# A change to a kernel

A Trainium2 kernel in raw Bass. Each change is traced through the code before it is run; then its result is given, and at the end why.

## The inputs

From the reference program:

~~~python
kernel_name = 'mk_macaron_d2_jaxref_r8_38a9f0'
~~~

The reference program's inputs, by name, type and shape:

~~~text
L0_attn_x: float32 [4, 512, 128]
L0_attn_w_attn: float32 [256, 128]
L0_attn_b_attn: float32 [256]
L0_attn_w_k2: float32 [128, 128]
L0_attn_b_k2: float32 [128]
L0_attn_w_proj: float32 [128, 128]
L0_attn_b_proj: float32 [128]
L0_ffn_W1: float32 [512, 128]
L0_ffn_b1: float32 [512]
L0_ffn_W2: float32 [128, 512]
L0_ffn_b2: float32 [128]
L1_attn_W_attn: float32 [128, 384]
L1_attn_b_attn: float32 [384]
L1_attn_W_proj: float32 [128, 128]
L1_attn_b_proj: float32 [128]
L1_ffn_Wr: float32 [128, 8]
L1_ffn_W1: float32 [8, 128, 512]
L1_ffn_W2: float32 [8, 512, 128]
~~~

## The kernel

This version passes the check below. Parts that the changes do not touch are left out, as marked.

~~~python
from contextlib import ExitStack
import numpy as np
import concourse.bass as bass
from concourse import mybir
F32 = mybir.dt.float32
F32R = mybir.dt.float32r
BF16 = mybir.dt.bfloat16
I32 = mybir.dt.int32
ALU = mybir.AluOpType
ACT = mybir.ActivationFunctionType
AX = mybir.AxisListType
P = 128
D = 128
B, T = 4, 512
NT = T // P
H, HD = 16, 8
HL = 4
NS = H // HL
VW = 32
FF = 512
NF = FF // P
E, CAP = 8, B * T // 8
LG = 256
FE = 512
NG = CAP // P
NTOK = B * T
LN_EPS = 1e-5
DEN_EPS = 1e-6
SCALE = 1.0 / np.sqrt(HD)
MA_SCALE = SCALE * 0.02
NPAIR = NT * (NT + 1) // 2
# ... lines 32 to 34 left out
def constants():
    p = np.arange(P)[:, None]
    f = np.arange(P)[None, :]
    parts = {
# ... lines 39 to 47 left out
        "down": np.broadcast_to(np.tile(np.arange(E, 0, -1.0), NT), (P, NT * E)),
        "slot_base": np.broadcast_to(np.tile(CAP * np.arange(E), NT), (P, NT * E)),
# ... lines 50 to 58 left out
var_eps rstd normed xt_mm xt_ready ffn_h ffn_act ffn_out ffn_base ffn_x x_in
qkv_mm proj_evac split_hi split_lo q_kept k_kept q_stacked k_stacked ma_q ma_k1 ma_k2 ma_k ma_hi ma_lo
mq_kept mk_kept mq_stacked mk_stacked ka_t_mm ka_tok v_aug smax_mm smax_red max_red max_t max_t_evac
max_rows st_mm exp_done pv_mm y_evac y_t rcp y_norm v_next err err_pad ma_mm ma_masked kv_mm kv_evac
ym_mm yar_mm yar_evac y_sum proj_mm attn_base attn_x x_kept
# ... lines 64 to 70 stand in the diff
          l1_w, l1_bv, l1_wp, l1_bp, wr, mw1, mw2, consts, out):
    ctx = ExitStack()
    with ctx:
        def sb(name, shape, dt=F32):
            return ctx.enter_context(nc.sbuf_tensor("sb_" + name, shape, dt))
# ... lines 76 to 80 left out
        pair = [psum(f"pair{i}", [P, 2, 512]) for i in range(2)]
        accum = [psum(f"accum{i}", [P, 512]) for i in range(2)]
        turn = [psum(f"turn{i}", [P, 512]) for i in range(2)]
# ... lines 84 to 88 left out
        def const(name):
            a, b = CONST_COLS[name]
            return cst[:, a:b]
        ident = const("ident")
# ... lines 93 to 103 left out
        l1w = sb("l1w", [P, 3 * D])
        l1wp = sb("l1wp", [P, D])
        wr_sb = sb("wr", [P, E])
        cols = sb("cols", [P, NF + 6])
        rows = sb("rows", [P, 4, D])
        x0 = sb("x0", [P, NT, D])
        x1 = sb("x1", [P, NT, D])
        x_base = sb("x_base", [P, NT, D])
        xa = sb("xa", [P, NT, D])
        xb = sb("xb", [P, NT, D])
        xn = [sb(f"xn{i}", [P, NT, D]) for i in range(3)]
        xnT = sb("xnT", [P, T])
        h_act = sb("h_act", [P, NF, T])
# ... lines 117 to 120 left out
        qf = sb("qf", [P, T])
        kf = sb("kf", [P, T])
        tmp = sb("tmp", [P, T])
        yT = sb("yT", [P, T])
        qs = sb("qs", [P, 2, T], F32R)
        ks = sb("ks", [P, 2, T], F32R)
        qaf = sb("qaf", [P, T])
        kaf = sb("kaf", [P, T])
        ka_tok = sb("ka_tok", [P, NT, D])
        with nc.sbuf_tensor("sb_k_pad", [P, H, T], F32R) as k_pad:
# ... lines 131 to 136 left out
        v_aug = sb("v_aug", [P, NT, H, VW])
        e_pad = sb("e_pad", [P, NT, H, VW])
        v_next = sb("v_next", [P, NT, D])
        err = v_next
        work = sb("work", [P, 4, 2, 512])
        y_ar = sb("y_ar", [P, NT, D])
        y_tmp = [sb(f"y_tmp{i}", [P, T]) for i in range(2)]
        kv = sb("kv", [P, NT - 1, D])
        kv1 = v_next[:].rearrange("p t d -> p (t d)")
# ... lines 146 to 148 left out
        rcp = sb("rcp", [P, NT * H])
        r8 = [sb(f"r8_{i}", [P, NT, E]) for i in range(6)]
        r1 = [sb(f"r1_{i}", [P, NT]) for i in range(9)]
        onehot_bf = sb("onehot_bf", [P, NT, E], BF16)
        carry = sb("carry", [P, E])
        spare = sb("spare", [P, NT])
# ... lines 155 to 160 stand in the diff
        yg = spent[:, 2:NT, NG * D:2 * NG * D].rearrange("p n (g d) -> p n g d", d=D)
        def dram(name, shape):
            return nc.dram_tensor(name, shape, F32, kind="Internal").ap()
        q_scr = dram("q_scr", [H, 4, HD, T])
# ... lines 165 to 176 left out
        def stk_rows(buf, hl, n):
            return buf[VW * hl:VW * hl + n].bitcast(F32)
        def bc(ap, n):
            return ap.unsqueeze(1).broadcast_to([P, n, ap.shape[1]])
# ... lines 181 to 187 stand in the diff
        block = ctx.enter_context(nc.Block())
        @block.sync
        def _(sp):
# ... lines 191 to 210 left out
            for hl in range(HL):
                r = VW * hl + 3 * HD
                dst = k_pad[r:r + 1].rearrange("r (s h) t -> r s h t", s=NS)[:, :, hl, :].bitcast(F32)
# ... lines 214 to 261 left out
                sp.dma_start(tile_rows(x_scr, b), xb[:]).then_inc(s["x_kept"], 16)
# ... lines 263 to 273 left out
            def experts(m):
                sp.wait_ge(s["scattered"], 16 * NT * B * (m + 1))
                for e in range(E):
# ... lines 277 to 279 left out
                    src = xe_scr[e * CAP:(e + 1) * CAP].rearrange("(g p) d -> p g d", p=P)
                    sp.dma_start(xg[:, n % 4], src).then_inc(xg_loaded[n % 4], 16)
# ... lines 282 to 284 left out
                answer(m, E - 1)
            def answer(m, e):
                n = E * m + e
                sp.wait_ge(s["ye_evac"], n + 1)
# ... lines 289 to 309 stand in the diff
                sp.wait_ge(s["x_kept"], 32 * B + 16)
                sp.dma_start(xa[:], tile_rows(x_scr, b)).then_inc(s["x_back"], 16)
                hold(sp, s["mixed"], NT * (B + b) + NT)
                sp.dma_start(tile_rows(out, b), xb[:]).then_inc(s["out_done"], 16)
# ... lines 314 to 317 left out
            sp.wait_ge(s["scattered"], 16 * NT * B * 2)
        @block.gpsimd
        def _(pool):
# ... lines 321 to 336 left out
            def rsqrt(r):
                hold(pool, s["moments"], NT * r + NT)
                pool.tensor_scalar(ve[:], mv[:, :, 1], LN_EPS, None, ALU.add).then_inc(s["var_eps"], 1)
                pool.wait_ge(s["var_eps"], r + 1)
                pool.tensor_tensor(rstd[:], ve[:], const("minus_half"), ALU.pow).then_inc(s["rstd"], 1)
            def add_bias(r, x, row, done):
                pool.wait_ge(s["normed"], NT * r + NT)
                pool.tensor_tensor(x[:], x[:], bc(rows[:, row, :], NT), ALU.add).then_inc(done, 1)
            def low(n, full, parts, sem, value):
                pool.wait_ge(sem, value)
                pool.tensor_tensor(parts[:, 1, :], full[:], parts[:, 0, :].bitcast(F32), ALU.subtract).then_inc(n, 1)
            def scatter(r):
                hold(pool, s["rank_j"], r + 1)
                pool.wait_ge(s["pad_zero"], 80)
                for t in range(NT):
                    pool.indirect_dma_start(xe_scr, bass.IndirectOffsetOnAxis(ap=slot[:, t:t + 1], axis=0),
                                            xn[2][:, t, :], None).then_inc(s["scattered"], 16)
            def gather(r, ready):
                for kept in ye_kept:
                    pool.wait_ge(kept, ready)
# ... lines 357 to 368 stand in the diff
                pool.tensor_copy(v_aug[:].rearrange("p t h v -> p (t h) v")[:, :, 0:HD],
                                 xn[1][:].rearrange("p t (h d) -> p (t h) d", d=HD)).then_inc(s["v_aug"], 1)
            def features(b):
# ... lines 372 to 386 stand in the diff
                rsqrt(2 * f)
                add_bias(2 * f, xa, 0, s["ffn_base"])
                if ahead:
# ... lines 390 to 418 stand in the diff
        def _(act):
            def xt(r):
                act.wait_ge(s["xt_mm"], r + 1)
                act.copy(xnT[:], turn[1][:]).then_inc(s["xt_ready"], 1)
            def gelu(f, fb, banks):
                act.wait_ge(s["ffn_h"], NF * f + fb + 1)
                act.activation(h_act[:, fb, :], banks[fb % len(banks)][:], ACT.Gelu,
                               bias=cols[:, fb:fb + 1]).then_inc(s["ffn_act"], 1)
            def router_exp(r):
                act.wait_ge(s["lg_sub"], r + 1)
                act.activation(r8[1][:], r8[0][:], ACT.Exp).then_inc(s["lg_exp"], 1)
            act.wait_ge(s["bias_prep"], 4)
            def front(step, b):
# ... lines 432 to 448 left out
            def features(b):
                act.wait_ge(s["ma_q"], b + 1)
                act.wait_ge(s["q_kept"], 48 * b + 48)
                act.copy(qs[:, 0, :], qaf[:]).then_inc(s["ma_hi"], 1)
                act.wait_ge(s["ma_k"], b + 1)
                act.wait_ge(s["k_kept"], 48 * b + 48)
                act.copy(ks[:, 0, :], kaf[:]).then_inc(s["ma_hi"], 1)
                act.wait_ge(s["ka_t_mm"], b + 1)
                act.copy(ka_tok[:].rearrange("p t d -> p (t d)"), turn[0][:]).then_inc(s["ka_tok"], 1)
# ... lines 458 to 491 left out
            act.wait_ge(s["scattered"], 16 * NT * B)
            def relu_experts(m):
                for e in range(E):
                    n = E * m + e
                    act.wait_ge(s["xg_t"], n + 1)
                    act.copy(y_tmp[n % 2][:, 0:CAP], turn[n % 2][:, 0:CAP]).then_inc(s["xg_evac"], 1)
# ... lines 498 to 525 stand in the diff
            dve.sem_inc(s["x_kept"], 16)
            dve.sem_inc(s["out_done"], 16)
            dve.wait_ge(s["loaded"], 16 * LOADS)
            w2_flat = w2[:].rearrange("p f d -> p (f d)")
            for i, w in enumerate((w1[:], w2_flat)):
                dve.tensor_reduce(wst[:, i:i + 1], w, AX.X, ALU.add, apply_absolute_value=True).then_inc(s["w_abs"], 1)
            dve.wait_ge(s["w_sum"], 1)
            dve.tensor_scalar(wst[:, 2:4], turn[0][:, 0:2], 1.0 / (FF * D), 1e-8, ALU.mult, ALU.max).then_inc(s["w_scale"], 1)
            dve.wait_ge(s["w_scale"], 1)
            dve.tensor_scalar(wst[:, 4:6], wst[:, 2:4], 0.5, None, ALU.mult).then_inc(s["w_half"], 1)
            dve.tensor_scalar(wst[:, 6:8], wst[:, 2:4], -0.5, None, ALU.mult).then_inc(s["w_half"], 1)
# ... lines 537 to 546 left out
            def moments(r, x):
                for t in range(NT):
                    dve.bn_stats(stats[:, t, :], x[:, t, :]).then_inc(s["stats"], 1)
                hold(dve, s["stats"], NT * r + NT)
                for t in range(NT):
                    dve.bn_aggr(mv[:, t, :], stats[:, t, :]).then_inc(s["moments"], 1)
            def normalise(r, x, dst):
                dve.wait_ge(s["rstd"], r + 1)
                for t in range(NT):
                    dve.tensor_scalar(dst[:, t, :], x[:, t, :], mv[:, t, 0:1], rstd[:, t:t + 1],
                                      ALU.subtract, ALU.mult).then_inc(s["normed"], 1)
            def norm(r, x, dst):
                moments(r, x)
                normalise(r, x, dst)
            def flat(a):
                return a[:].rearrange("p t d -> p (t d)")
# ... lines 563 to 568 left out
            def route(r, b):
# ... lines 570 to 612 left out
                dve.tensor_copy(slot_all[:, bass.ds(b * NT, NT)], slot[:]).then_inc(s["rank_i"], 1)
                dve.tensor_scalar(spare[:], spare[:], float(T), None, ALU.add).then_inc(s["rank_b"], 1)
# ... lines 615 to 619 left out
            def front_mid(b):
                f = ffn_of_front(b)
                ffn_x(f, x0, x1)
                moments(2 * f + 1, x1)
# ... lines 624 to 632 stand in the diff
                dve.reciprocal(kaf[:], tmp[:]).then_inc(s["ma_k"], 1)
            def maxima(b, first, last):
                for n in range(first, last):
                    hs, i = n // (NPAIR // 2), 2 * (n % (NPAIR // 2))
# ... lines 637 to 660 left out
            def batch(b, ahead):
# ... lines 662 to 669 left out
                if ahead:
                    dve.wait_ge(s["v_next"], 32 * b + 32)
                    normalise(2 * ffn_of_front(b + 1) + 1, x1, xn[1])
                answers_out(b, 2)
                if ahead:
                    split_hi(b + 1, 0)
                answers_divide(b, 2)
                if ahead:
# ... lines 678 to 683 stand in the diff
                        dve.wait_ge(s["ym_mm"], NT * b + (n - 4) // 2 + 1)
                    dve.tensor_tensor(work[:, n % 4].rearrange("p a (h q) -> p (a h) q", h=HL),
                                      pair[n % 2][:].rearrange("p a (h q) -> p (a h) q", h=HL),
                                      bc(const("key_before"), 2 * HL), ALU.mult).then_inc(s["ma_masked"], 1)
                    if n % 2 == 1 and n // 2 < NT - 1:
                        dve.wait_ge(s["kv_mm"], (NT - 1) * b + n // 2 + 1)
                        dve.tensor_tensor(kv[:, n // 2, :], turn[0][:, 0:D], const("same_head"), ALU.mult).then_inc(s["kv_evac"], 1)
                dve.wait_ge(s["ym_mm"], NT * b + NT)
                dve.wait_ge(s["yar_evac"], b + 1)
                dve.scalar_tensor_tensor(out=yT[:], in0=accum[0][:], scalar=SCALE, in1=y_tmp[0][:],
                                         op0=ALU.mult, op1=ALU.add).then_inc(s["y_sum"], 1)
                if ahead:
                    maxima(b + 1, 0, 1)
                f = ffn_of_tail(b)
                dve.wait_ge(s["proj_mm"], b + 1)
                dve.wait_ge(s["attn_base"], b + 1)
                dve.tensor_tensor(flat(xa), accum[1][:], flat(x_base), ALU.add).then_inc(s["attn_x"], 1)
# ... lines 701 to 707 stand in the diff
                dve.wait_ge(s["x_kept"], 16 * b + 16)
                ffn_x(f, xa, xb)
                moments(2 * f + 1, xb)
                if ahead:
                    maxima(b + 1, 12, 13)
                else:
                    dve.wait_ge(s["scattered"], 16 * NT * b)
# ... lines 715 to 718 left out
                route(b, b)
            front_in(0)
            front_mid(0)
# ... lines 722 to 728 stand in the diff
                batch(b, True)
            batch(B - 1, False)
            def relu_experts(m):
                for e in range(E):
                    n = E * m + e
                    dve.wait_ge(s["h_mm"], n + 1)
                    dve.tensor_scalar(work[:, n % 2, 1, :], pair[n % 2][:, 1, :], 0.0, None, ALU.max).then_inc(s["h_relu_v"], 1)
                    dve.wait_ge(s["ye_mm"], n + 1)
# ... lines 737 to 800 stand in the diff
                return pe.matmul(dst, lhsT, rhs, start=start, stop=stop, skip_group_check=True)
            def tile(a, t):
                return a[:, t * P:(t + 1) * P]
            def turn_tiles(dst, src):
# ... lines 805 to 807 left out
            def xt(r, x):
                pe.wait_ge(s["normed"], NT * r + NT)
                turn_tiles(turn[1], x).then_inc(s["xt_mm"], 1)
# ... lines 811 to 824 left out
            def route(r, ln):
                pe.wait_ge(s["xt_ready"], ln + 1)
                for t in range(NT):
                    last = mm(accum[0][:, LG + t * E:LG + (t + 1) * E], tile(xnT, t), wr_sb[:])
                last.then_inc(s["lg_mm"], 1)
                pe.wait_ge(s["top_onehot"], r + 1)
                for t in range(NT):
                    dst = accum[0][:, t * E:(t + 1) * E]
                    mm(dst, before_bf[:], onehot_bf[:, t, :], stop=t == 0)
                    for before in range(t):
                        mm(dst, ones_bf[:], onehot_bf[:, before, :], start=False, stop=before == t - 1)
                for t in range(NT):
                    last = mm(accum[0][:, NT * E:NT * E + E], ones_bf[:], onehot_bf[:, t, :], start=t == 0, stop=t == NT - 1)
                last.then_inc(s["rank_mm"], 1)
                pe.wait_ge(s["rank_c"], 2 * r + 2)
# ... lines 840 to 843 left out
            def front(step, b):
# ... lines 845 to 851 left out
                elif step == 7:
                    pe.wait_ge(s["xt_ready"], 2 * f + 2)
                    mm(accum[1][:], tile(wqk, 0), xnT[:]).then_inc(s["qkv_mm"], 1)
                elif step == 8:
                    mm(turn[1][:], tile(wqk, 1), xnT[:]).then_inc(s["qkv_mm"], 1)
# ... lines 857 to 863 stand in the diff
                last.then_inc(s["ka_t_mm"], 1)
            pairs = [(qt, kt) for qt in range(NT) for kt in range(qt + 1)]
            def max_scores(b, first, last_n):
# ... lines 867 to 869 left out
                for n in range(first, last_n):
                    hs, i = n // (NPAIR // 2), 2 * (n % (NPAIR // 2))
                    if n >= 2:
                        pe.wait_ge(s["smax_red"], NS * NPAIR // 2 * b + n - 1)
                    for a in range(2):
                        qt, kt = pairs[i + a]
                        dst = pair[n % 2][:, a, :]
# ... lines 877 to 886 left out
            def batch(b, ahead):
                def scores(n):
                    hs, kt = n // NT, n % NT
                    w = T - P * kt
                    for pr in range(2):
                        u = 2 * n + pr
                        if u >= 2:
                            pe.wait_ge(s["exp_done"], 2 * NS * NT * b + u - 1)
                        for a in range(2):
                            dst = pair[u % 2][:, a, :]
                            mm(dst[:, 0:w], tile(k_pad[:, HL * hs + 2 * pr + a, :], kt), q_stk[:, hs, kt * P:T], stop=False)
                            last = mm(dst[:, 0:P], ident_bf[:], add_k_bf[:], start=False)
                        last.then_inc(s["st_mm"], 1)
                def answers(n):
                    hs, kt = n // NT, n % NT
                    w = T - P * kt
                    pe.wait_ge(s["exp_done"], 2 * NS * NT * b + 2 * n + 2)
                    if kt == 0 and hs >= 1:
                        pe.wait_ge(s["y_evac"], NS * b + hs)
                    for hl in range(HL):
                        last = mm(accum[0][VW * hl:VW * hl + VW, kt * P:T], v_aug[:, kt, HL * hs + hl, :],
                                  work[:, 2 * (n % 2) + hl // 2, hl % 2, 0:w], start=kt == 0, stop=kt == NT - 1)
                    last.then_inc(s["pv_mm"], 1)
# ... lines 910 to 928 left out
                def ma_scores(t):
                    for pr in range(2):
# ... lines 931 to 933 left out
                        for a in range(2):
                            hs = 2 * pr + a
# ... lines 936 to 938 left out
                def ma_answers(t):
                    dst = tile(accum[0], t)
# ... lines 941 to 944 left out
                    for hl in range(HL):
                        for hs in range(NS):
                            last = mm(accum[0][VW * hs:VW * hs + VW, t * P:(t + 1) * P], e_pad[:, t, HL * hs + hl, :],
                                      tile(work[:, (2 * t + hs // 2) % 4, hs % 2, :], hl),
                                      start=t == 0 and hl == 0, stop=hl == HL - 1)
                    last.then_inc(s["ym_mm"], 1)
                pe.wait_ge(s["mq_stacked"], 64 * b + 64)
# ... lines 952 to 959 stand in the diff
                        if t:
                            pe.wait_ge(s["kv_evac"], (NT - 1) * b + t)
                        mm(turn[0][:, 0:D], ka_tok[:, t, :], err[:, t, :], start=t == 0, stop=True).then_inc(s["kv_mm"], 1)
# ... lines 963 to 966 left out
                turn_tiles(turn[1], y_ar).then_inc(s["yar_mm"], 1)
# ... lines 968 to 970 left out
                for t in range(NT):
                    last = mm(tile(accum[1], t), tile(yT, t), wp[:])
# ... lines 973 to 979 stand in the diff
                    pe.wait_ge(s["ka_tok"], b + 2)
                for i in range(NF + 1):
                    ffn_step(f, i, TAIL_BANKS)
                    if ahead:
                        max_scores(b + 1, 4 + 2 * i, 6 + 2 * i)
                xt(2 * f + 1, xn[2])
                if ahead:
                    max_scores(b + 1, 14, NS * NPAIR // 2)
                    max_turn(b + 1)
# ... lines 989 to 995 stand in the diff
            max_turn(0)
            with pe.Fori(0, B - 1) as b:
                batch(b, True)
            batch(B - 1, False)
            def experts(m):
# ... lines 1001 to 1027 left out
                for e in range(E):
                    if e + 1 < E:
                        up(e + 1)
# ... lines 1031 to 1054 stand in the diff
                            pe.wait_ge(s["l1_masked"], 2 * NT * b + n - 1)
                        for a in range(2):
                            hs = 2 * pr + a
# ... lines 1058 to 1064 stand in the diff
                        pe.wait_ge(s["l1_yev"], NT * b + t)
                    for hs in range(NS):
                        if t:
                            mm(tile(accum[0], hs), tile(kv1, hs), tile(qaf, t), stop=False)
                        for hl in range(HL):
# ... lines 1070 to 1096 stand in the diff
    import concourse.bacc as _bacc
    from concourse import mybir as _mybir
# ... lines 1099 to 1123 left out
~~~

## The check

Each version is built for the chip and then run in the instruction-level simulator with its race detector on. The run must end, and the outputs must be finite and agree with the reference within bounds. A version can fail by a data race, a semaphore race, a deadlock, NaN or inf, wrong values, a read of memory that it has not written, or a refusal by the build. The simulator fills memory that was never written with NaN and refuses most reads of bytes that still belong to an earlier tile.

## Change 1, to the kernel above

~~~diff
--- before.py
+++ after.py
@@ -64,7 +64,7 @@
 lg_mm lg_max lg_sub lg_exp top_eq top_cand top_max top_onehot top_sum top_p rank_mm rank_a rank_b rank_c
 rank_d rank_e rank_f rank_g rank_h rank_i rank_j scattered
 xg0 xg1 xg2 xg3 xg_t xg_evac h_mm h_relu_a h_relu_v ye_mm ye_evac ye_kept0 ye_kept1
-gate_in idx_in gathered x_back mixed l1_mm l1_relu l1_min l1_exp l1_feat l1_hi l1_lo l1_v
+gate_in idx_in gathered x_back mixed l1_mm l1_relu l1_min l1_exp l1_feat l1_hi l1_lo l1_v l1_vaug l1_qaf
 l1_kt l1_ktok l1_qkept l1_kkept l1_qstk l1_kstk l1_s l1_masked l1_kv l1_kvev l1_y l1_yev l1_yt l1_den l1_rcp l1_yn
 l1_y1t l1_y1ev l1_out l1_base l1_x out_done consts_bf bias_prep""".split()
 def build(nc, x_in, bias_cols, w_attn_t, w_k2_t, w_proj_t, b_proj, w1_t, w2_t, b2,
@@ -155,6 +155,8 @@
         slot = sb("slot", [P, NT], I32)
         slot_all = sb("slot_all", [P, NTOK // P], I32)
         gate_all = sb("gate_all", [P, NTOK // P])
+        slot_in = sb("slot_in", [P, NT], I32)
+        q_feat, v_new = h_act[:, 0, :], h_act[:, 1, :]
         spent = e_pad[:].rearrange("p t h v -> p t (h v)")
         xg = spent[:, :, 0:NG * D].rearrange("p n (g d) -> p n g d", d=D)
         ye = spent[:, 0:2, NG * D:2 * NG * D].rearrange("p n (g d) -> p n g d", d=D)
@@ -181,7 +183,11 @@
         def ffn_of_front(b):
             return 0 if isinstance(b, int) and b == 0 else 2 * b - 1
         def ffn_of_tail(b):
-            return 2 * B - 1 if isinstance(b, int) else 2 * b + 2
+            return 2 * B - 1 if isinstance(b, int) and b == B - 1 else 2 * b + 2
+        def norm_of_entry(b):
+            return 4 * B + ffn_of_front(b)
+        def norm_of_exit(b):
+            return 4 * B + ffn_of_tail(b)
         def hold(eng, sem, value):
             eng.wait_ge(sem, value)
             eng.sem_inc(s["held"], 1)
@@ -289,21 +295,32 @@
                 dst = ye_scr[e * CAP:(e + 1) * CAP].rearrange("(g p) d -> p g d", p=P)
                 sp.dma_start(dst, ye[:, n % 2]).then_inc(ye_kept[n % 2], 16)
             experts(0)
-            with sp.Fori(0, B) as b:
-                sp.wait_ge(s["x_kept"], 16 * B + 16)
+            def x_in_again(b):
                 sp.dma_start(xa[:], tile_rows(x_scr, b)).then_inc(s["x_back"], 16)
-                sp.wait_ge(s["l1_lo"], 2 * b + 1)
+            def stack_l1(b):
+                hold(sp, s["l1_lo"], 2 * b + 1)
                 stack(qs, mq_scr, s["l1_qkept"], (0, 1, 0))
-                sp.wait_ge(s["l1_lo"], 2 * b + 2)
+                hold(sp, s["l1_lo"], 2 * b + 2)
                 stack(ks, mk_scr, s["l1_kkept"], (0, 0, 1))
-                sp.wait_ge(s["l1_qkept"], 48 * b + 48)
+                hold(sp, s["l1_qkept"], 48 * b + 48)
+                if not (isinstance(b, int) and b == 0):
+                    hold(sp, s["l1_s"], 2 * NT * b)
                 for hl in range(HL):
                     sp.dma_start(pad_rows(qa_pad, hl, 24), heads(mq_scr, hl)).then_inc(s["l1_qstk"], 16)
-                sp.wait_ge(s["l1_kkept"], 48 * b + 48)
+                hold(sp, s["l1_kkept"], 48 * b + 48)
                 for hl in range(HL):
                     sp.dma_start(stk_rows(ka_stk, hl, 24), heads(mk_scr, hl)).then_inc(s["l1_kstk"], 16)
+            def x_out_again(b):
                 hold(sp, s["l1_x"], b + 1)
                 sp.dma_start(tile_rows(x_scr, b), xb[:]).then_inc(s["x_kept"], 16)
+            sp.wait_ge(s["x_kept"], 16 * B + 16)
+            x_in_again(0)
+            stack_l1(0)
+            with sp.Fori(0, B - 1) as b:
+                x_in_again(b + 1)
+                stack_l1(b + 1)
+                x_out_again(b)
+            x_out_again(B - 1)
             experts(1)
             with sp.Fori(0, B) as b:
                 sp.wait_ge(s["mixed"], NT * (B + b))
@@ -357,12 +374,14 @@
                 hold(pool, s["idx_in"], r + 1)
                 for t in range(NT):
                     pool.indirect_dma_start(yg[:, t // 2, t % 2, :], None, ye_scr,
-                                            bass.IndirectOffsetOnAxis(ap=slot[:, t:t + 1], axis=0)).then_inc(s["gathered"], 16)
-            def front(b):
+                                            bass.IndirectOffsetOnAxis(ap=slot_in[:, t:t + 1], axis=0)).then_inc(s["gathered"], 16)
+            def front_first(b):
                 f = ffn_of_front(b)
                 rsqrt(2 * f)
                 add_bias(2 * f, x0, 0, s["ffn_base"])
-                rsqrt(2 * f + 1)
+            def front_second(b):
+                rsqrt(2 * ffn_of_front(b) + 1)
+            def front_third(b):
                 low(s["split_lo"], qf, qs, s["split_hi"], 2 * b + 1)
                 low(s["split_lo"], kf, ks, s["split_hi"], 2 * b + 2)
             def values(b):
@@ -372,15 +391,16 @@
                 low(s["split_lo"], qaf, qs, s["ma_hi"], 2 * b + 1)
                 low(s["split_lo"], kaf, ks, s["ma_hi"], 2 * b + 2)
                 pool.tensor_tensor(x_base[:], x1[:], bc(rows[:, 1, :], NT), ALU.add).then_inc(s["attn_base"], 1)
+            def errors(b, hs):
+                pool.wait_ge(s["y_norm"], NS * b + hs + 1)
+                if hs == 0:
+                    pool.wait_ge(s["v_next"], 32 * b + 32)
+                value, answer = (a[:].rearrange("p t (s h d) -> p s t h d", s=NS, h=HL)[:, hs] for a in (v_next, y_ar))
+                blocks = e_pad[:].rearrange("p t (s h) v -> p s t (h v)", s=NS)[:, hs]
+                dst = bass.AP(e_pad, blocks.offset, [blocks.ap[0], blocks.ap[1], [VW + HD, HL], [1, HD]])
+                pool.tensor_tensor(dst, value, answer, ALU.subtract).then_inc(s["err_pad"], 1)
+                pool.tensor_tensor(value, value, answer, ALU.subtract).then_inc(s["err"], 1)
             def tail(b, ahead):
-                hold(pool, s["y_norm"], NS * b + NS)
-                pool.wait_ge(s["v_next"], 32 * b + 32)
-                pool.tensor_tensor(err[:], v_next[:], y_ar[:], ALU.subtract).then_inc(s["err"], 1)
-                hold(pool, s["err"], b + 1)
-                for hl in range(HL):
-                    dst = e_pad[:].rearrange("p t (s h) v -> p h (t s) v", s=NS)[:, hl, :, HD * hl:HD * hl + HD]
-                    src = err[:].rearrange("p t (s h d) -> p h (t s) d", s=NS, h=HL)[:, hl]
-                    pool.tensor_copy(dst, src).then_inc(s["err_pad"], 1)
                 if ahead:
                     values(b + 1)
                 f = ffn_of_tail(b)
@@ -390,29 +410,55 @@
                     features(b + 1)
                 rsqrt(2 * f + 1)
                 scatter(b)
-            front(0)
+            front_first(0)
+            front_second(0)
+            front_third(0)
             pool.wait_ge(s["zeroed"], 9)
             values(0)
             features(0)
             with pool.Fori(0, B - 1) as b:
-                front(b + 1)
+                front_first(b + 1)
+                errors(b, 0)
+                errors(b, 1)
+                front_second(b + 1)
+                errors(b, 2)
+                front_third(b + 1)
+                errors(b, 3)
                 tail(b, True)
+            for hs in range(NS):
+                errors(B - 1, hs)
             tail(B - 1, False)
             pool.wait_ge(s["rank_b"], 2 * B)
             pool.memset(carry[:], 0.0).then_inc(s["zeroed"], 1)
             pool.tensor_copy(spare[:], const("spare_slot")).then_inc(s["zeroed"], 1)
-            with pool.Fori(0, B) as b:
+            def enter(b):
                 gather(b, 8 * E)
-                rsqrt(4 * B + 2 * b)
-                add_bias(4 * B + 2 * b, xb, 3, s["l1_base"])
+                rsqrt(norm_of_entry(b))
                 pool.wait_ge(s["l1_exp"], 2 * b + 1)
-                pool.tensor_tensor(qaf[:], qf[:], tmp[:], ALU.add).then_inc(s["l1_feat"], 1)
+                pool.tensor_tensor(q_feat, qf[:], tmp[:], ALU.add).then_inc(s["l1_feat"], 1)
                 pool.wait_ge(s["l1_exp"], 2 * b + 2)
                 pool.tensor_tensor(kaf[:], kf[:], y_tmp[0][:], ALU.add).then_inc(s["l1_feat"], 1)
-                low(s["l1_lo"], qaf, qs, s["l1_hi"], 2 * b + 1)
+                low(s["l1_lo"], q_feat, qs, s["l1_hi"], 2 * b + 1)
                 low(s["l1_lo"], kaf, ks, s["l1_hi"], 2 * b + 2)
-                rsqrt(4 * B + 2 * b + 1)
+            def switch_values(b):
+                pool.wait_ge(s["l1_v"], b + 1)
+                pool.tensor_copy(v_aug[:].rearrange("p t h v -> p (t h) v")[:, :, 0:HD],
+                                 v_new.rearrange("p (t h d) -> p (t h) d", t=NT, h=H)).then_inc(s["l1_vaug"], 1)
+            def switch_base(b):
+                pool.tensor_tensor(x_base[:], x1[:], bc(rows[:, 3, :], NT), ALU.add).then_inc(s["l1_base"], 1)
+            enter(0)
+            switch_values(0)
+            switch_base(0)
+            with pool.Fori(0, B - 1) as b:
+                enter(b + 1)
+                hold(pool, s["l1_y"], NT * b + NT)
+                hold(pool, s["l1_v"], b + 2)
+                switch_values(b + 1)
+                rsqrt(norm_of_exit(b))
+                switch_base(b + 1)
                 scatter(B + b)
+            rsqrt(norm_of_exit(B - 1))
+            scatter(2 * B - 1)
             with pool.Fori(0, B) as b:
                 gather(B + b, 16 * E)
         @block.scalar
@@ -498,28 +544,42 @@
                     act.wait_ge(s["h_mm"], n + 1)
                     act.activation(work[:, n % 2, 0, :], pair[n % 2][:, 0, :], ACT.Relu).then_inc(s["h_relu_a"], 1)
             relu_experts(0)
-            with act.Fori(0, B) as b:
-                xt(4 * B + 2 * b)
-                bq, bk = cols[:, NF + 3:NF + 4], cols[:, NF + 4:NF + 5]
-                act.wait_ge(s["l1_mm"], 3 * b + 1)
-                act.activation(qf[:], pair[0][:, 0, :], ACT.Relu, bias=bq).then_inc(s["l1_relu"], 1)
-                act.wait_ge(s["l1_mm"], 3 * b + 2)
-                act.activation(kf[:], pair[0][:, 1, :], ACT.Relu, bias=bk).then_inc(s["l1_relu"], 1)
-                act.wait_ge(s["l1_min"], 2 * b + 1)
-                act.activation(tmp[:], tmp[:], ACT.Exp).then_inc(s["l1_exp"], 1)
-                act.wait_ge(s["l1_min"], 2 * b + 2)
-                act.activation(y_tmp[0][:], y_tmp[0][:], ACT.Exp).then_inc(s["l1_exp"], 1)
-                act.wait_ge(s["l1_feat"], 2 * b + 1)
-                act.copy(qs[:, 0, :], qaf[:]).then_inc(s["l1_hi"], 1)
-                act.wait_ge(s["l1_feat"], 2 * b + 2)
-                act.copy(ks[:, 0, :], kaf[:]).then_inc(s["l1_hi"], 1)
+            def enter(step, b):
+                if step == 0:
+                    xt(norm_of_entry(b))
+                elif step <= 2:
+                    i = step - 1
+                    act.wait_ge(s["l1_mm"], 3 * b + i + 1)
+                    act.activation((qf, kf)[i][:], turn[1][:], ACT.Relu,
+                                   bias=cols[:, NF + 3 + i:NF + 4 + i]).then_inc(s["l1_relu"], 1)
+                    act.wait_ge(s["l1_min"], 2 * b + i + 1)
+                    least = (tmp, y_tmp[0])[i]
+                    act.activation(least[:], least[:], ACT.Exp).then_inc(s["l1_exp"], 1)
+                else:
+                    act.wait_ge(s["l1_feat"], 2 * b + 1)
+                    act.copy(qs[:, 0, :], q_feat).then_inc(s["l1_hi"], 1)
+                    act.wait_ge(s["l1_feat"], 2 * b + 2)
+                    act.copy(ks[:, 0, :], kaf[:]).then_inc(s["l1_hi"], 1)
+            def switch(b):
+                act.copy(qaf[:], q_feat).then_inc(s["l1_qaf"], 1)
                 act.wait_ge(s["l1_kt"], b + 1)
-                act.copy(ka_tok[:].rearrange("p t d -> p (t d)"), turn[1][:]).then_inc(s["l1_ktok"], 1)
+                act.copy(ka_tok[:].rearrange("p t d -> p (t d)"), turn[0][:]).then_inc(s["l1_ktok"], 1)
+            def leave(b, ahead):
                 act.wait_ge(s["l1_y1t"], b + 1)
                 act.copy(yT[:], turn[1][:]).then_inc(s["l1_y1ev"], 1)
-                xt(4 * B + 2 * b + 1)
+                if ahead:
+                    switch(b + 1)
+                xt(norm_of_exit(b))
                 router_exp(B + b)
-                act.wait_ge(s["scattered"], 16 * NT * (B + b) + 16 * NT)
+            for step in range(4):
+                enter(step, 0)
+            switch(0)
+            with act.Fori(0, B - 1) as b:
+                for step in range(4):
+                    enter(step, b + 1)
+                leave(b, True)
+            leave(B - 1, False)
+            act.wait_ge(s["scattered"], 16 * NT * 2 * B)
             relu_experts(1)
         @block.vector
         def _(dve):
@@ -624,9 +684,10 @@
             def split_hi(b, i):
                 dve.wait_ge(s["proj_evac"], 3 * b + i + 1)
                 dve.tensor_copy((qs, ks)[i][:, 0, :], (qf, kf)[i][:]).then_inc(s["split_hi"], 1)
-            def features(b):
+            def query_features(b):
                 dve.scalar_tensor_tensor(out=qaf[:], in0=qf[:], scalar=0.02, in1=qf[:],
                                          op0=ALU.mult, op1=ALU.min).then_inc(s["ma_q"], 1)
+            def key_features(b):
                 dve.wait_ge(s["proj_evac"], 3 * b + 3)
                 dve.tensor_scalar(tmp[:], tmp[:], 1.0, None, ALU.add).then_inc(s["ma_k1"], 1)
                 dve.wait_ge(s["ma_k1"], b + 1)
@@ -678,6 +739,8 @@
                     split_hi(b + 1, 1)
                 answers_out(b, 3)
                 answers_divide(b, 3)
+                if ahead:
+                    key_features(b + 1)
                 for n in range(2 * NT):
                     dve.wait_ge(s["ma_mm"], 2 * NT * b + n + 1)
                     if n >= 4:
@@ -701,7 +764,7 @@
                 dve.wait_ge(s["attn_x"], b + 1)
                 moments(2 * f, xa)
                 if ahead:
-                    features(b + 1)
+                    query_features(b + 1)
                 normalise(2 * f, xa, xn[0])
                 if ahead:
                     maxima(b + 1, 1, 12)
@@ -722,7 +785,8 @@
             normalise(1, x1, xn[1])
             split_hi(0, 0)
             split_hi(0, 1)
-            features(0)
+            key_features(0)
+            query_features(0)
             maxima(0, 0, NS * NPAIR // 2)
             max_of_tiles(0)
             with dve.Fori(0, B - 1) as b:
@@ -737,64 +801,94 @@
                     if n >= 2:
                         dve.wait_ge(ye_kept[n % 2], 16 * (n // 2))
                     dve.tensor_copy(ye[:, n % 2].rearrange("p g d -> p (g d)"), accum[n % 2][:, 0:NG * D]).then_inc(s["ye_evac"], 1)
-            def combine(r, b, scattered):
-                dve.wait_ge(s["scattered"], 16 * NT * scattered)
-                dve.tensor_copy(slot[:], slot_all[:, bass.ds(b * NT, NT)]).then_inc(s["idx_in"], 1)
+            def combine(r, b, dst):
+                dve.tensor_copy(slot_in[:], slot_all[:, bass.ds(b * NT, NT)]).then_inc(s["idx_in"], 1)
                 dve.tensor_copy(r1[8][:], gate_all[:, bass.ds(b * NT, NT)]).then_inc(s["gate_in"], 1)
                 dve.wait_ge(s["gate_in"], r + 1)
                 dve.wait_ge(s["x_back"], 16 * r + 16)
                 dve.wait_ge(s["gathered"], 16 * NT * r + 16 * NT)
                 for t in range(NT):
-                    dve.scalar_tensor_tensor(out=xb[:, t, :], in0=yg[:, t // 2, t % 2, :], scalar=r1[8][:, t:t + 1],
+                    dve.scalar_tensor_tensor(out=dst[:, t, :], in0=yg[:, t // 2, t % 2, :], scalar=r1[8][:, t:t + 1],
                                              in1=xa[:, t, :], op0=ALU.mult, op1=ALU.add).then_inc(s["mixed"], 1)
                 dve.wait_ge(s["mixed"], NT * r + NT)
             relu_experts(0)
             dve.wait_ge(s["zeroed"], 11)
-            with dve.Fori(0, B) as b:
-                combine(b, b, b + B)
-                norm(4 * B + 2 * b, xb, xn[1])
-                for i, z in enumerate((tmp, y_tmp[0])):
-                    dve.wait_ge(s["l1_relu"], 2 * b + i + 1)
-                    dve.tensor_scalar(z[:], pair[0][:, i, :], cols[:, NF + 3 + i:NF + 4 + i], 0.0,
-                                      ALU.add, ALU.min).then_inc(s["l1_min"], 1)
+            def enter_in(b):
+                combine(b, b, x1)
+                norm(norm_of_entry(b), x1, xn[1])
+            def least(b, i):
+                dve.wait_ge(s["l1_mm"], 3 * b + i + 1)
+                dve.tensor_scalar((tmp, y_tmp[0])[i][:], turn[1][:], cols[:, NF + 3 + i:NF + 4 + i], 0.0,
+                                  ALU.add, ALU.min).then_inc(s["l1_min"], 1)
+            def values(b):
                 dve.wait_ge(s["l1_mm"], 3 * b + 3)
-                dve.tensor_tensor(v_aug[:, :, :, 0:HD],
-                                  pair[1][:, 0, :].rearrange("p (t h d) -> p t h d", t=NT, h=H),
-                                  rows[:, 2, :].rearrange("p (h d) -> p h d", h=H).unsqueeze(1).broadcast_to([P, NT, H, HD]),
-                                  ALU.add).then_inc(s["l1_v"], 1)
-                for t in range(NT):
-                    for pr in range(2):
-                        n = 2 * t + pr
-                        dve.wait_ge(s["l1_s"], 2 * NT * b + n + 1)
-                        if n >= 4:
-                            dve.wait_ge(s["l1_y"], NT * b + (n - 4) // 2 + 1)
-                        dve.tensor_tensor(work[:, n % 4].rearrange("p a (h q) -> p (a h) q", h=HL),
-                                          pair[n % 2][:].rearrange("p a (h q) -> p (a h) q", h=HL),
-                                          bc(const("key_upto"), 2 * HL), ALU.mult).then_inc(s["l1_masked"], 1)
+                dve.tensor_tensor(v_new.rearrange("p (t d) -> p t d", t=NT), turn[1][:].rearrange("p (t d) -> p t d", t=NT),
+                                  bc(rows[:, 2, :], NT), ALU.add).then_inc(s["l1_v"], 1)
+            def mask(b, t):
+                for pr in range(2):
+                    n = 2 * t + pr
+                    dve.wait_ge(s["l1_s"], 2 * NT * b + n + 1)
+                    if n >= 4:
+                        dve.wait_ge(s["l1_y"], NT * b + (n - 4) // 2 + 1)
+                    dve.tensor_tensor(work[:, n % 4].rearrange("p a (h q) -> p (a h) q", h=HL),
+                                      pair[n % 2][:].rearrange("p a (h q) -> p (a h) q", h=HL),
+                                      bc(const("key_upto"), 2 * HL), ALU.mult).then_inc(s["l1_masked"], 1)
+            def state(b, t):
+                dve.wait_ge(s["l1_kv"], (NT - 1) * b + t + 1)
+                if t:
                     dve.wait_ge(s["l1_y"], NT * b + t + 1)
-                    dve.tensor_copy(y_tmp[1][:], accum[0][:]).then_inc(s["l1_yev"], 1)
-                    if t < NT - 1:
-                        dve.wait_ge(s["l1_kv"], (NT - 1) * b + t + 1)
-                        dve.tensor_tensor(kv1, accum[1][:], const("same_head_v"), ALU.mult).then_inc(s["l1_kvev"], 1)
-                    dve.wait_ge(s["l1_yt"], NT * b + t + 1)
-                    y = turn[0][:].rearrange("p (h v) -> p h v", v=VW)
-                    dve.tensor_scalar(rcp[:, 0:H], y[:, :, HD], DEN_EPS, None, ALU.add).then_inc(s["l1_den"], 1)
-                    dve.wait_ge(s["l1_den"], NT * b + t + 1)
-                    dve.reciprocal(rcp[:, H:2 * H], rcp[:, 0:H]).then_inc(s["l1_rcp"], 1)
-                    dve.wait_ge(s["l1_rcp"], NT * b + t + 1)
-                    dve.tensor_tensor(y_ar[:, t, :].rearrange("p (h d) -> p h d", d=HD), y[:, :, 0:HD],
-                                      rcp[:, H:2 * H].unsqueeze(2).broadcast_to([P, H, HD]), ALU.mult).then_inc(s["l1_yn"], 1)
+                dve.tensor_tensor(kv1, accum[1][:], const("same_head_v"), ALU.mult).then_inc(s["l1_kvev"], 1)
+            def numerators(b, t):
+                dve.wait_ge(s["l1_y"], NT * b + t + 1)
+                if t:
+                    dve.wait_ge(s["l1_yt"], NT * b + t)
+                dve.tensor_copy(y_tmp[1][:], accum[0][:]).then_inc(s["l1_yev"], 1)
+            def divide(b, t):
+                dve.wait_ge(s["l1_yt"], NT * b + t + 1)
+                y = turn[0][:].rearrange("p (h v) -> p h v", v=VW)
+                dve.tensor_scalar(rcp[:, 0:H], y[:, :, HD], DEN_EPS, None, ALU.add).then_inc(s["l1_den"], 1)
+                dve.wait_ge(s["l1_den"], NT * b + t + 1)
+                dve.reciprocal(rcp[:, H:2 * H], rcp[:, 0:H]).then_inc(s["l1_rcp"], 1)
+                dve.wait_ge(s["l1_rcp"], NT * b + t + 1)
+                dve.tensor_tensor(y_ar[:, t, :].rearrange("p (h d) -> p h d", d=HD), y[:, :, 0:HD],
+                                  rcp[:, H:2 * H].unsqueeze(2).broadcast_to([P, H, HD]), ALU.mult).then_inc(s["l1_yn"], 1)
+            def attend(b, ahead):
+                mask(b, 0)
+                state(b, 0)
+                for t in range(NT):
+                    if t + 1 < NT:
+                        mask(b, t + 1)
+                    numerators(b, t)
+                    if t + 1 < NT - 1:
+                        state(b, t + 1)
+                    divide(b, t)
+                    if ahead and t == 1:
+                        enter_in(b + 1)
+                    if ahead and t == 2:
+                        least(b + 1, 0)
+                if ahead:
+                    least(b + 1, 1)
+                    values(b + 1)
                 dve.wait_ge(s["l1_out"], b + 1)
                 dve.wait_ge(s["l1_base"], b + 1)
                 dve.wait_ge(s["x_kept"], 16 * (B + b) + 16)
-                dve.tensor_tensor(flat(xb), accum[1][:], flat(xb), ALU.add).then_inc(s["l1_x"], 1)
+                dve.tensor_tensor(flat(xb), accum[1][:], flat(x_base), ALU.add).then_inc(s["l1_x"], 1)
                 dve.wait_ge(s["l1_x"], b + 1)
-                norm(4 * B + 2 * b + 1, xb, xn[2])
+                moments(norm_of_exit(b), xb)
+                hold(dve, s["scattered"], 16 * NT * (B + b))
+                normalise(norm_of_exit(b), xb, xn[2])
                 route(B + b, b)
+            enter_in(0)
+            least(0, 0)
+            least(0, 1)
+            values(0)
+            with dve.Fori(0, B - 1) as b:
+                attend(b, True)
+            attend(B - 1, False)
             relu_experts(1)
             with dve.Fori(0, B) as b:
                 dve.wait_ge(s["out_done"], 16 * b + 16)
-                combine(B + b, b, 2 * B)
+                combine(B + b, b, xb)
         @block.tensor
         def _(pe):
             def mm(dst, lhsT, rhs, start=True, stop=True):
@@ -857,7 +951,7 @@
                 elif step == 9:
                     pe.wait_ge(s["proj_evac"], 3 * b + 1)
                     mm(accum[1][:], wk2[:], xnT[:]).then_inc(s["qkv_mm"], 1)
-            def key_features(b):
+            def turn_keys(b):
                 pe.wait_ge(s["ma_k"], b + 1)
                 for t in range(NT):
                     last = pe.transpose(tile(turn[0], t), tile(kaf, t), ident)
@@ -952,8 +1046,8 @@
                 pe.wait_ge(s["mk_stacked"], 64 * b + 64)
                 pe.wait_ge(s["ka_tok"], b + 1)
                 ma_scores(0)
-                pe.wait_ge(s["err"], b + 1)
-                pe.wait_ge(s["err_pad"], HL * b + HL)
+                pe.wait_ge(s["err"], NS * b + NS)
+                pe.wait_ge(s["err_pad"], NS * b + NS)
                 pe.wait_ge(s["y_norm"], NS * b + NS)
                 for t in range(NT):
                     if t < NT - 1:
@@ -973,7 +1067,7 @@
                 last.then_inc(s["proj_mm"], 1)
                 f = ffn_of_tail(b)
                 if ahead:
-                    key_features(b + 1)
+                    turn_keys(b + 1)
                 xt(2 * f, xn[0])
                 if ahead:
                     max_scores(b + 1, 2, 4)
@@ -989,7 +1083,7 @@
                 route(b, 2 * f + 1)
             for step in range(FRONT_STEPS):
                 front(step, 0)
-            key_features(0)
+            turn_keys(0)
             pe.wait_ge(s["pad_one"], 64)
             max_scores(0, 0, NS * NPAIR // 2)
             pe.wait_ge(s["ka_tok"], 1)
@@ -1031,24 +1125,29 @@
                     down(e)
             pe.wait_ge(s["experts_loaded"], 16 * 2 * E)
             experts(0)
-            with pe.Fori(0, B) as b:
-                xt(4 * B + 2 * b, xn[1])
-                pe.wait_ge(s["xt_ready"], 4 * B + 2 * b + 1)
-                mm(pair[0][:, 0, :], tile(l1w, 0), xnT[:]).then_inc(s["l1_mm"], 1)
-                mm(pair[0][:, 1, :], tile(l1w, 1), xnT[:]).then_inc(s["l1_mm"], 1)
-                for t in range(NT):
-                    last = mm(tile(pair[1][:, 0, :], t), tile(xnT, t), tile(l1w, 2))
-                last.then_inc(s["l1_mm"], 1)
+            def enter(step, b):
+                if step == 0:
+                    xt(norm_of_entry(b), xn[1])
+                elif step <= 2:
+                    if step == 1:
+                        pe.wait_ge(s["xt_ready"], norm_of_entry(b) + 1)
+                    else:
+                        pe.wait_ge(s["l1_relu"], 2 * b + 1)
+                        pe.wait_ge(s["l1_min"], 2 * b + 1)
+                    mm(turn[1][:], tile(l1w, step - 1), xnT[:]).then_inc(s["l1_mm"], 1)
+                else:
+                    pe.wait_ge(s["l1_relu"], 2 * b + 2)
+                    pe.wait_ge(s["l1_min"], 2 * b + 2)
+                    for t in range(NT):
+                        last = mm(tile(turn[1], t), tile(xnT, t), tile(l1w, 2))
+                    last.then_inc(s["l1_mm"], 1)
+            def turn_key_features(b):
                 pe.wait_ge(s["l1_feat"], 2 * b + 2)
                 for t in range(NT):
-                    last = pe.transpose(tile(turn[1], t), tile(kaf, t), ident)
+                    last = pe.transpose(tile(turn[0], t), tile(kaf, t), ident)
                 last.then_inc(s["l1_kt"], 1)
-                pe.wait_ge(s["l1_qstk"], 64 * b + 64)
-                pe.wait_ge(s["l1_kstk"], 64 * b + 64)
-                pe.wait_ge(s["l1_v"], b + 1)
-                pe.wait_ge(s["l1_min"], 2 * b + 2)
-                pe.wait_ge(s["l1_ktok"], b + 1)
-                def l1_scores(t):
+            def attend(b, ahead):
+                def scores(t):
                     for pr in range(2):
                         n = 2 * t + pr
                         if n >= 2:
@@ -1058,7 +1157,12 @@
                             last = mm(pair[n % 2][:, a, :], tile(ka_stk[:, hs, :], t),
                                       qa_pad[:, HL * hs:HL * hs + HL, t * P:(t + 1) * P])
                         last.then_inc(s["l1_s"], 1)
-                def l1_answers(t):
+                def state(t):
+                    if t:
+                        pe.wait_ge(s["l1_kvev"], (NT - 1) * b + t)
+                    mm(accum[1][:], ka_tok[:, t, :], v_aug[:, t].rearrange("p h v -> p (h v)"),
+                       start=t == 0).then_inc(s["l1_kv"], 1)
+                def answers(t):
                     pe.wait_ge(s["l1_masked"], 2 * NT * b + 2 * t + 2)
                     if t:
                         pe.wait_ge(s["l1_kvev"], (NT - 1) * b + t)
@@ -1070,27 +1174,48 @@
                             last = mm(accum[0][VW * hl:VW * hl + VW, hs * P:(hs + 1) * P], v_aug[:, t, HL * hs + hl, :],
                                       tile(work[:, (2 * t + hs // 2) % 4, hs % 2, :], hl), start=t == 0)
                     last.then_inc(s["l1_y"], 1)
-                l1_scores(0)
-                for t in range(NT):
-                    l1_answers(t)
-                    if t < NT - 1:
-                        mm(accum[1][:], ka_tok[:, t, :], v_aug[:, t].rearrange("p h v -> p (h v)"),
-                           start=t == 0).then_inc(s["l1_kv"], 1)
-                        l1_scores(t + 1)
+                pe.wait_ge(s["l1_qstk"], 64 * b + 64)
+                pe.wait_ge(s["l1_kstk"], 64 * b + 64)
+                pe.wait_ge(s["l1_vaug"], b + 1)
+                pe.wait_ge(s["l1_qaf"], b + 1)
+                pe.wait_ge(s["l1_ktok"], b + 1)
+                scores(0)
+                state(0)
+                for t in range(NT):
+                    if t + 1 < NT:
+                        scores(t + 1)
+                    answers(t)
+                    if t + 1 < NT - 1:
+                        state(t + 1)
                     pe.wait_ge(s["l1_yev"], NT * b + t + 1)
                     if t:
                         pe.wait_ge(s["l1_yn"], NT * b + t)
                     for hs in range(NS):
                         last = pe.transpose(tile(turn[0], hs), tile(y_tmp[1], hs), ident)
                     last.then_inc(s["l1_yt"], 1)
+                    if ahead and t == 2:
+                        enter(0, b + 1)
+                        enter(1, b + 1)
+                if ahead:
+                    enter(2, b + 1)
+                    enter(3, b + 1)
+                    pe.wait_ge(s["l1_v"], b + 2)
                 pe.wait_ge(s["l1_yn"], NT * b + NT)
                 turn_tiles(turn[1], y_ar).then_inc(s["l1_y1t"], 1)
                 pe.wait_ge(s["l1_y1ev"], b + 1)
                 for t in range(NT):
                     last = mm(tile(accum[1], t), tile(yT, t), l1wp[:])
                 last.then_inc(s["l1_out"], 1)
-                xt(4 * B + 2 * b + 1, xn[2])
-                route(B + b, 4 * B + 2 * b + 1)
+                if ahead:
+                    turn_key_features(b + 1)
+                xt(norm_of_exit(b), xn[2])
+                route(B + b, norm_of_exit(b))
+            for step in range(4):
+                enter(step, 0)
+            turn_key_features(0)
+            with pe.Fori(0, B - 1) as b:
+                attend(b, True)
+            attend(B - 1, False)
             experts(1)
 def kernel(**inputs):
     import numpy as _np
~~~

### Trace

1. Hunks in order.
- Semaphores `l1_vaug`, `l1_qaf` are added.
- `slot_in` is added, and `q_feat`, `v_new` are views of `h_act[:, 0]` and `h_act[:, 1]`.
- `norm_of_entry`, `norm_of_exit` are added; `ffn_of_tail` tests for `B - 1`.
- SP's second loop becomes `x_in_again`, `stack_l1`, `x_out_again`, one batch ahead.
- Pool: `gather` uses `slot_in`; `front` splits in three; `errors(b, hs)` replaces the error block; `enter`, `switch_values`, `switch_base` are added.
- ACT: `enter`, `switch`, `leave`, with `turn[1]` in place of `pair[0]`.
- DVE: `key_features` moves up; `combine` takes a destination; `least`, `values`, `mask`, `state`, `numerators`, `divide`, `attend` are added.
- PE: `err` thresholds change; `enter` goes through `turn[1]`, keys through `turn[0]`; attention is pipelined.

2. Norm numbers. With B=4, entries are 16 + (0, 1, 3, 5) and exits 16 + (2, 4, 6, 7). DVE runs entry 0, entry 1, exit 0, entry 2, exit 1, entry 3, exit 2, exit 3, which is 16 to 23 in order. Pool's `rsqrt` calls and ACT's and PE's `xt` calls follow the same sequence. `ffn_of_tail(B - 1)` is still 7. No gap.

3. `errors`. For hs=1 the block starts at element 4·32=128; the hl step is VW+HD=40, so hl=2 lands at head 6, column 16. The old slice was head 4·hs+hl, columns 8·hl: the same addresses. `dst` is computed before `value` is overwritten by the same Pool core on the same partitions. Each call increments `err` and `err_pad` once, so PE's `NS * b + NS` is met after four calls. Can Pool stall DVE? `front_second` needs y_norm 2 of the batch first, `front_third` needs 3; the printed DVE code has the second normalisation before `answers_divide(b, 2)` and both `split_hi` calls before `answers_out(b, 3)`. DVE lines 662 to 669 are left out, so the first two divisions cannot be read there.

4. `key_features(b + 1)` writes `tmp` and `kaf` earlier. Readers of the old `kaf` (ACT's copy, Pool's `low`, PE's transpose) belong to the tail of batch b-1; Pool reaches `errors(b, ...)` and `front(b + 1)` only after its `low`, and PE reaches this batch's scores only after its transposes. The `proj_evac` wait of 3(b+1)+3 moved with it. Closed on the printed lines.

5. SP. `x_in_again(b + 1)` overwrites `xa`; `combine(b)` read it before `l1_lo` could reach 2b+1, which `stack_l1(b)` held. `qa_pad` is rewritten after `hold(sp, s["l1_s"], 2 * NT * b)`: for batch 1 the value is 8, all of batch 0's scores. `ka_stk` comes later on SP. `mq_scr` is rewritten after the new `l1_lo`, which follows PE's wait on `l1_qstk` for the previous batch.

6. `combine(b + 1)` into `x1`. `switch_base(b)` reads `x1` on Pool ahead of the gather for b+1; DVE waits for that `gathered`. `x_base` is rewritten after `rsqrt(norm_of_exit(b))`, whose moments follow DVE's `l1_x` wait. `slot_in` is rewritten only after the prior gather was awaited. Removing the scattered wait in `combine` is covered by `hold(dve, s["scattered"], 16 * NT * (B + b))` before `xn[2]` and `slot` change: 64 for b=0, scaled to 16·4·4=256 in total.

7. PE and DVE in `attend`, batch 0, for deadlock.
- t=0: PE runs scores 0, state 0, scores 1 (masked 1, 2), answers 0 (y=1), then state 1 after kvev 1, then waits yev 1. DVE runs mask 0, state 0, mask 1, numerators 0, then `state(b, 1)` wanting kv 2 and y 2.
- PE passes yev 1, gives yt 1, then scores 2 (masked 3, 4), answers 1 (kvev 1, yev 1), y=2. DVE goes on, divides 0.
- t=1: DVE runs mask 2, numerators 1, then state 2 wants y 3. PE has yn 1, yt 2, scores 3 (masked 5, 6), answers 2 with kvev 2: y=3. DVE divides 1 and enters `enter_in(1)`.
- t=2: DVE runs mask 3 and numerators 2; PE passes yev 3, yn 2, yt 3, then `enter(0)` finds `normed`. DVE divides 2 and then waits l1_mm 4, given by PE's `enter(1)`.
- t=3: answers 3 need masked 8, kvev 3; DVE finishes, `least(1)` waits on `enter(2)`, which waits on relu 3 and min 3.
No cycle appears.

8. New aliases. `v_new` is rewritten after PE waited for `l1_vaug` of the prior batch; `v_aug` after `hold(pool, s["l1_y"], NT * b + NT)`. `q_feat` is rewritten after `l1_exp`, which ACT raises after its `switch` copy. `qaf` changes after `l1_y1t`, past the last answers. All are written before they are read.

9. PSUM bank `turn[1]` in `enter`. It is 512 fp32, exactly one bank. PE's step 1 increments `l1_mm` to 3b+1. ACT has `act.wait_ge(s["l1_mm"], 3 * b + i + 1)` and then `act.activation((qf, kf)[i][:], turn[1][:], ACT.Relu, ...`. DVE has `dve.wait_ge(s["l1_mm"], 3 * b + i + 1)` and then `dve.tensor_scalar(..., turn[1][:], ...`. What orders the two reads? The removed line was `dve.wait_ge(s["l1_relu"], 2 * b + i + 1)`, which put DVE after ACT. Now both engines are released by the same matmul increment. The Trainium skill's PSUM page counts a ScalarE read with a VectorE read of one bank and quadrant as a `PSUM_COLLISION`, reads against reads included, with wrong data for the readers.

10. Could another wait separate them? Batch 0: DVE finishes `enter_in(0)` and waits at `least(0, 0)`; ACT finishes `xt` and waits at the same value. The next ACT semaphore DVE could see is none before its read; ACT waits for `l1_min` only after its relu. PE's waits on `l1_relu` and `l1_min` in step 2 protect the next write alone. The same holds for i=1, where both sit at 3b+2. `values` is clean, since ACT does not read the third product.

11. Other shared banks. `accum[0]` is rewritten after `l1_yev`, `accum[1]` after `l1_kvev`, `turn[0]` after `l1_yn` or `l1_ktok`. The relu of the experts splits `pair` between two different banks. Only step 9 leaves two engines in one bank.

12. Weighing. The data flow, counts and buffer lifetimes hold on the printed lines. The one unordered pair is ACT's Relu and DVE's min, both reading `turn[1]` on one `l1_mm` value, first met in batch 0 of the second layer. Both are reads, so a detector that looks only for a write in the pair would let it by; as a bank conflict it is a fault at each entry. The forecast is a PSUM bank conflict, with a pass as the alternative.

Verdict before the run: it fails with a data race (chance of passing: 45 in 100).

### Result

The version failed with a data race.

~~~text
PsumBankConflict: PSUM bank conflict (core 0): Activation READ(ps_turn1) and the earlier DVE READ(ps_turn1) both use PSUM bank 7, partitions 0-31, and nothing orders them: the earlier instruction is DVE instruction #553 and engine Activation is only synchronized with DVE instructions through #552.
Prior Instruction I-2103 : DVE TensorScalarPtr wait:S[s_l1_mm]>=1 out=[dt.float32@sb_tmp_set:[[512, 128], [1, 512]]] in=[dt.float32@ps_turn1_set:[[512, 128], [1, 512]], dt.float32@sb_cols_set+7:[[10, 128], [1, 1]], 0] op0=AluOpType.add reverse0=False op1=AluOpType.min reverse1=False apply_transpose=False is_tensor_scalar_addr=False is_scalar_tensor_tensor=False is_tensor_tensor_scan=False negate_second_output=False  update:S[s_l1_min]++1
Current Instruction I-1294 : ACT Activation wait:S[s_l1_mm]>=1 out=[dt.float32@sb_qf_set:[[512, 128], [1, 512]]] in=[dt.float32@ps_turn1_set:[[512, 128], [1, 512]], dt.float32@sb_cols_set+7:[[10, 128], [1, 1]], 1, 0] func=ActivationFunctionType.Relu  update:S[s_l1_relu]++1
~~~

## Trying a fix

Step 9 already found this fault. The message's prior DVE TensorScalarPtr is `least(0, 0)` and its current Activation is the Relu of `enter(1, 0)`; both wait for `s_l1_mm` at 1 and read `ps_turn1`, bank 7. DVE must wait for `l1_relu` again.

~~~diff
--- before.py
+++ after.py
@@ -818,5 +818,5 @@
                 norm(norm_of_entry(b), x1, xn[1])
             def least(b, i):
-                dve.wait_ge(s["l1_mm"], 3 * b + i + 1)
+                dve.wait_ge(s["l1_relu"], 2 * b + i + 1)
                 dve.tensor_scalar((tmp, y_tmp[0])[i][:], turn[1][:], cols[:, NF + 3 + i:NF + 4 + i], 0.0,
                                   ALU.add, ALU.min).then_inc(s["l1_min"], 1)
~~~

Relu follows the product and now precedes the min, for both values of `i`; PE's existing waits keep the next product behind both reads. ACT asks for `l1_min` only after its Relu has raised `l1_relu`, so no cycle forms, and the counts 2b+1 and 2b+2 match one increment per Relu. The remaining risk is a later fault in the second layer's pipelined loop, which the first message stopped short of; the printed waits there appear sound. Chance of passing: 80 in 100.

The patched version failed with a data race.

~~~text
RaceCondition: Single-core race (core 0)
WRITE(sb_x1) without proper synchronization with prior op READ(sb_x1) which is Pool instruction #144, but this WRITE is only synchronized with Pool instructions through #143.
Prior Instruction I-681 :  PL TensorTensor out=[dt.float32@sb_x_base_set:[[512, 128], [1, 512]]] in=[dt.float32@sb_x1_set:[[512, 128], [1, 512]], dt.float32@sb_rows_set+384:[[512, 128], [0, 4], [1, 128]]] op=AluOpType.add  update:S[s_l1_base]++1
[cut]
~~~

### A second try, on top of the first

The bank conflict is gone; a race that it hid now shows. The prior operation, Pool #144, is `switch_base`: it reads `x1` into `x_base` and raises `l1_base`. The write to `x1` is likely `combine(b + 1, b + 1, x1)`, since the message is cut. Step 6 let Pool's program order and `gathered` cover this pair. Issuing the gather does not prove the earlier addition complete, so that DMA count carries no order for it. The known #143 fits `switch_values`, reached through `l1_vaug` and PE's `l1_s`. The change moved `combine` to `x1` and ran it at t=1, while DVE's `l1_base` wait stayed after the loop. DVE must wait for b+1 before `enter_in(b + 1)`. Pool's reads of `v_new`, `tmp` and `y_tmp[0]`, which DVE also overwrites ahead, are covered through PE's waits.

~~~diff
--- before.py
+++ after.py
@@ -864,4 +864,5 @@
                     divide(b, t)
                     if ahead and t == 1:
+                        dve.wait_ge(s["l1_base"], b + 1)
                         enter_in(b + 1)
                     if ahead and t == 2:
~~~

`switch_base(b)` brings `l1_base` to b+1, so the new wait ends only after that read of `x1`. Pool reaches it before the loop for batch 0 and after `norm_of_exit(b - 1)` otherwise, needing nothing from later in DVE's `attend(b)`, so no cycle arises. The next increment follows DVE's moments for exit b, after the wait. Another hidden lifetime in the second layer remains possible; the printed waits for the other buffers appear to hold. Chance of passing: 77 in 100.

The patched version passed the check.

The run confirms that the two waits cure both races in the simulator; it was not run on a chip. No run tested the second wait alone. "DVE must wait for b+1 before `enter_in(b + 1)`" is too strong: only the `x1` write needs the order, so the wait could stand inside `combine` before that write. The first forecast's "appear sound" was false. Given up: `slot_in` and `r1[8]` copied before `l1_base`.

## Why change 1 failed

The Trainium skill's PSUM page decides the first fault: reads collide too. It measured an error and mostly wrong reader data, so a chip would be harmed whenever the reads overlap (not run). The old `l1_relu` wait separated them.

For `x1`, the GPSIMD page's rule decides: completion gates what waits on an instruction's semaphore, not the next Pool instruction. Before the change, `combine` wrote `xb`, not `x1`.

The trace in hindsight. Steps 9 and 10 decided the first fault. Step 6 is false in "64 for b=0, scaled to 16·4·4=256 in total": `16 * NT * (B + b)` is 256 at b=0, and all scatters sum to 512. Step 6 also closed `x1` by Pool putting `switch_base(b)` "ahead of the gather", which is issue order; the second run refused that pair, and the patched version adds the wait on `l1_base`. So step 11's "Only step 9" holds for banks, while step 12's "buffer lifetimes hold on the printed lines" and "The one unordered pair" are false, both because of `x1`. Step 12's doubt about a detector that looks only for a write is settled: two reads were refused. Step 3 left the first two divisions unread behind left-out lines.

To carry over. When a change replaces a chained wait (`l1_relu`) with the producer's own semaphore (`l1_mm`), check whether two engines then access one PSUM bank and quadrant with no order between them; two reads collide too. When a buffer gets a new writer (`x1`), look for a wait that cannot end before its earlier readers have completed, such as one on the reader's own semaphore (`l1_base`); for a compute reader, the count of a DMA that is merely issued after it is no such wait.
